# A change to a kernel

A Trainium2 kernel in raw Bass. Each change is traced through the code before it is run; then its result is given, and at the end why.

## The inputs

From the reference program:

~~~python
kernel_name = 'mk_macaron_d1_jaxref_r8_d0baf5'
~~~

The reference program's inputs, by name, type and shape:

~~~text
L0_attn_x: float32 [4, 1024, 128]
L0_attn_w_q12: float32 [128, 256]
L0_attn_w_k12: float32 [128, 256]
L0_attn_w_v: float32 [128, 128]
L0_attn_lambda_q1: float32 [128]
L0_attn_lambda_k1: float32 [128]
L0_attn_lambda_q2: float32 [128]
L0_attn_lambda_k2: float32 [128]
L0_ffn_Wr: float32 [8, 128]
L0_ffn_br: float32 [8]
L0_ffn_W1: float32 [8, 512, 128]
L0_ffn_b1: float32 [8, 512]
L0_ffn_W2: float32 [8, 128, 512]
L0_ffn_b2: float32 [8, 128]
L0_ffn_gamma: float32 [128]
L0_ffn_beta: float32 [128]
~~~

## The kernel

This version passes the check below. Parts that the changes do not touch are left out, as marked.

~~~python
import concourse.bass as bass
from concourse import mybir
import itertools
from contextlib import ExitStack
F32 = mybir.dt.float32
F32R = mybir.dt.float32r
I32 = mybir.dt.int32
ALU = mybir.AluOpType
ACT = mybir.ActivationFunctionType
AX_X = mybir.AxisListType.X
PE, DVE, ACTE = mybir.EngineType.PE, mybir.EngineType.DVE, mybir.EngineType.Activation
P = 128
# ... lines 13 to 15 left out
    def then(self, ins):
        ins.then_inc(self.sem, 1)
        self.n += 1
        self.eng.wait_ge(self.sem, self.n)
def macaron_kernel(nc, x_in, w_q12, w_k12, w_v, lq1, lk1, lq2, lk2, Wr, br, W1, b1, W2, b2, gamma, beta, out):
    BATCHES, S, D = x_in.shape
    E, F, _ = W1.shape
    TB = S // P
# ... lines 24 to 26 left out
    PAIRS = 2 * TB
    GB = BATCHES // 2
    GN = GB * S
    REGION = GN + P
# ... lines 31 to 34 left out
    EPS = 1e-5
    SCALE = float(D) ** -0.25
    LAMBDA_INIT = 0.8
    OUT_GAIN = (1.0 - LAMBDA_INIT) ** -2
    QG = 4
# ... lines 40 to 44 left out
    with ctx:
        def sb(name, cols, dt=F32, parts=P):
            return ctx.enter_context(nc.sbuf_tensor(name, [parts, cols], dt))
        def sem(name):
            return ctx.enter_context(nc.semaphore(name))
        banks = ctx.enter_context(nc.psum_tensor("banks", [P, 8 * 512], F32))
        def bank(i, a=0, b=512):
            return banks[:, i * 512 + a:i * 512 + b]
# ... lines 53 to 63 left out
        wv = sb("wv", D)
        ident, ones, upper = sb("ident", P), sb("ones", P), sb("upper", P)
        lamv, lamp, lame, nlam = sb("lamv", 4), sb("lamp", 2), sb("lame", 2), sb("nlam", 1)
        nhalf, minus = sb("nhalf", TB), sb("minus", 1)
        st_x, st_r = sb("st_x", TB * 6), sb("st_r", TB * 6)
# ... lines 69 to 84 left out
        shift = sb("shift", 2 * E)
        sidx = sb("sidx", GSLOTS, parts=1)
        block_at = sb("block_at", SLOTS, I32, parts=1)
        row_of = sb("row_of", SLOTS, I32, parts=1)
        padrows = sb("padrows", ROW)
        xn = [sb(f"xn{i}", TB * D) for i in range(2)]
        sum_r = sb("sum_r", TB * D)
        xnTh, xnTl = sb("xnTh", S, F32R), sb("xnTl", S, F32R)
# ... lines 93 to 108 stand in the diff
        zat = [0]
        def lent_z(n):
            zat[0] += n
            return zb[0:1, zat[0] - n:zat[0]]
# ... lines 113 to 133 stand in the diff
            "rows_copied", "tgtT_ps", "tgtT_sb", "logits_ps", "lg_read", "gap_ready", "gap_exp", "cnt_ready",
# ... lines 135 to 141 stand in the diff
        counts_ready = sem("counts_ready")
        found_rows = sem("found_rows")
        cc_ready = sem("cc_ready")
# ... lines 145 to 163 left out
        def staged(T, c, n=1):
            return w1s[:, T % 2 * F + c * P:T % 2 * F + (c + n) * P]
        def hT_at(T, c):
            return bank(2 + 2 * (T % 2) + 2 * c // FC, c % (FC // 2) * P, (c % (FC // 2) + 1) * P)
        def hT_of(T, c):
# ... lines 169 to 176 stand in the diff
        rs, nm = ([t[:, i * TB:(i + 1) * TB] for i in range(LN)] for t in (rss, nms))
        blocks_v = blocks[:, :].rearrange("p (e c) -> p e c", e=E)
        dest_v = dest[:, :].rearrange("p (t k) -> p t k", k=2)
        assert BATCHES == 4
# ... lines 181 to 190 left out
        def expert_offset(eng, s):
            _, values = nc.values_load_multi_w_load_instructions(
# ... lines 193 to 201 left out
        GROUPS = TB // QG
# ... lines 203 to 211 left out
        LAST_AT, LAST_BY = GSLOTS + 9, 9
        def halves_of(tiles):
            return range(tiles * TB // 2, (tiles + 1) * TB // 2)
# ... lines 215 to 224 left out
        def _(sp):
            for b in range(BATCHES):
                sp.dma_start(x[:, b * TB * D:(b + 1) * TB * D], x_v[b]).then_inc(x_loaded[b], 16)
            sp.dma_start(raw1.rearrange("f (g d) -> f g d", d=D), W1.rearrange("e (c f) d -> f (e c) d", f=P)).then_inc(w_loaded, 16)
            sp.dma_start(raw2.rearrange("d (e f) -> d e f", e=E), W2.rearrange("e d f -> d e f")).then_inc(w_loaded, 16)
            sp.dma_start(qkw[:, 0:2 * D], w_q12).then_inc(small_loaded, 16)
            sp.dma_start(qkw[:, 2 * D:4 * D], w_k12).then_inc(small_loaded, 16)
            sp.dma_start(wv[:, :], w_v).then_inc(small_loaded, 16)
            for i, l in enumerate((lq1, lk1, lq2, lk2)):
                sp.dma_start(lamv[:, i:i + 1], l.rearrange("(d a) -> d a", a=1)).then_inc(small_loaded, 16)
            sp.dma_start(gammab[:, :], gamma.partition_broadcast(P)).then_inc(small_loaded, 16)
            sp.dma_start(betab[:, :], beta.partition_broadcast(P)).then_inc(small_loaded, 16)
            sp.dma_start(blocks_v[:, :, B2_AT:BLOCK], b2.partition_broadcast(P)).then_inc(small_loaded, 16)
            sp.wait_ge(masks_made, 1)
            for g in range(2):
                sp.dma_start(rows[g][E * REGION:, :], padrows[:, :]).then_inc(pads_sent, 16)
            def pad(g, e):
                at = sp.value_load(carry_i[0:1, g * E + e:g * E + e + 1], min_val=0, max_val=E * REGION)
                sp.dma_start(rows[g][bass.ds(at, P), :], padrows[:, :]).then_inc(pads_sent, 16)
            def group_ready(p, g):
                sp.wait_ge(table_ready, 2 * p + g + 1)
                sp.wait_ge(pads_sent, 16 * (2 + E * (2 * p + g + 1)))
                for par in range(2):
                    sp.wait_ge(rows_sent[par], 16 * PAIRS * (2 * p + g + 1))
            def load(p, s):
                T, g = SLOTS * p + s, s // GSLOTS
                r = T % RING
                at = sp.value_load(row_of[0:1, s:s + 1], min_val=0, max_val=E * REGION)
                if T >= RING:
                    wait_apart(sp, (xT_ps, T - RING + 1))
                if T >= RING and p:
                    wait_apart(sp, y_gone(T))
                sp.dma_start(xt[:, r * ROW:(r + 1) * ROW], rows[g][bass.ds(at, P), :]).then_inc(xt_loaded[r], 16)
            def write_y(s):
                r = s % RING
                wait_apart(sp, (y_sb, s + 1))
                sp.dma_start(yrows[s // GSLOTS][s % GSLOTS * P:(s % GSLOTS + 1) * P, :], ys[:, r * D:(r + 1) * D]).then_inc(y_written[r], 16)
            def all_sent(g):
                for r in range(RING):
                    sp.wait_ge(y_sent[r], sent(SLOTS + GSLOTS * (g + 1), r) - sent(SLOTS, r))
            def pads(p, g):
                sp.wait_ge(counts_ready, 2 * p + g + 1)
# ... lines 267 to 270 left out
            sp.wait_ge(wT_ps, 2 * E)
            for s in range(SLOTS):
                if s == RING:
                    sp.wait_ge(counts_ready, 2)
# ... lines 275 to 280 left out
                    write_y(s - Y_BEHIND)
            for s in range(SLOTS - Y_BEHIND, SLOTS):
                write_y(s)
# ... lines 284 to 290 stand in the diff
                if 30 <= s < 30 + E:
                    pad(1, s - 30)
                if s == GSLOTS:
                    group_ready(1, 1)
                load(1, s)
                if s == GSLOTS + RING - 1:
                    all_sent(0)
                    for b in range(GB):
                        sp.dma_start(zs[b][:, :], results_v[b]).then_inc(zs_loaded[b], 16)
            all_sent(1)
            for b in range(GB, BATCHES):
                for h in range(2):
                    c = slice(h * TB * D, (h + 1) * TB * D)
                    sp.dma_start(zs[b][:, c], results_v[b][:, c]).then_inc((zs_loaded[b], zs_rest[b - GB])[h], 16)
            for b in range(GB):
                sp.wait_ge(x_done, b + 1)
                sp.dma_start(out_v[b], x[:, b * TB * D:(b + 1) * TB * D]).then_inc(stored, 16)
            for i in range(2 * GB):
                sp.wait_ge(x_done, GB + i + 1)
                c = slice(i % 2 * TB * D // 2, (i % 2 + 1) * TB * D // 2)
                sp.dma_start(out_v[GB + i // 2][:, c], x[:, (GB + i // 2) * TB * D:][:, c]).then_inc(stored, 16)
            sp.wait_ge(stored, 16 * 3 * GB)
        @block.gpsimd
        def _(pool):
# ... lines 315 to 336 left out
            def rstd(n, tiles=range(TB)):
                c = slice(tiles[0], tiles[-1] + 1)
                rs_n, nm_n = rs[n % LN][:, c], nm[n % LN][:, c]
                wait_apart(pool, (ln_stats, n + 1))
# ... lines 341 to 343 left out
                pool.tensor_scalar(nm_n, nm_n, -1.0, 0.0, ALU.mult, ALU.add).then_inc(ln_rstd, 1)
            def scatter(p, b, pieces=range(2 * TB)):
                if pieces[0] == 0:
                    wait_apart(pool, (slots_ready, BATCHES * p + b + 1), (rows_copied, BATCHES * p + b + 1))
                for i in pieces:
                    j, k = i // 2, i % 2
                    pool.indirect_dma_start(rows[b // GB], bass.IndirectOffsetOnAxis(slot_v[:, b, j, k:k + 1], 0),
                                            rows_of(p, b)[:, j, k, :], None).then_inc(rows_sent[b % 2], 16)
            def gather(b, pieces):
                for i in pieces:
# ... lines 354 to 358 left out
                    pool.indirect_dma_start(zb[:, i * D:(i + 1) * D], None, yrows[b // GB],
                                            bass.IndirectOffsetOnAxis(slot[:, b * PAIRS + i:b * PAIRS + i + 1], 0)).then_inc(z_loaded[i // TB], 16)
# ... lines 361 to 363 left out
            def send(s):
                T = SLOTS + s
                r = T % RING
                wait_apart(pool, (y_sb, T + 1))
                pool.indirect_dma_start(results, bass.IndirectOffsetOnAxis(xt_v[:, r, D:ROW].bitcast(I32), 0),
# ... lines 369 to 379 stand in the diff
                scatter(0, b)
            for s in range(SLOTS):
                wait_apart(pool, (y_sb, s + 1))
                if s < PAIRS:
                    i = 2 * s % PAIRS
                    scatter(0, GB + s // TB, range(i, i + 2))
# ... lines 386 to 396 left out
            def ratio(b, i):
                c = slice(i, i + 1)
                wait_apart(pool, (p_ready, 2 * (TB * b + i) + 2))
                steps.then(pool.tensor_tensor(cc[:, c], l2[:, c], minus[:, :], ALU.pow))
                pool.tensor_scalar(cc[:, c], cc[:, c], l1[:, c], nlam[:, 0:1], ALU.mult, ALU.mult).then_inc(cc_ready, 1)
            n = BATCHES + 2
# ... lines 403 to 415 stand in the diff
                        rstd(n)
                        n += 1
                    if b < 2 and 1 <= i:
                        gather(b + 2, range(16 * (i - 1) // 7, 16 * i // 7))
                    if b == 2 and i >= 6:
                        scatter(1, 0, range(3 * (i - 6), 3 * (i - 5)))
                    if b == 3 and i < 3:
# ... lines 423 to 433 stand in the diff
                    rstd(n)
                if ROWS_AT <= s < ROWS_AT + TB:
                    i = 2 * (s - ROWS_AT)
                    scatter(1, BATCHES - 1, range(i, i + 2))
# ... lines 438 to 442 left out
        def _(act):
# ... lines 444 to 446 left out
            def weights(experts):
                for g in experts:
                    act.wait_ge(wT_ps, 2 * g + 1)
                    act.activation(blocks_v[:, g, 0:F], bank(g % 2), ACT.Copy).then_inc(w1_sb, 1)
            def normalise(dst, src, n, tiles=range(TB)):
                act.wait_ge(ln_rstd, n + 1)
                for j in tiles:
                    ins = act.activation(dst(j), src[:, j * D:(j + 1) * D], ACT.Identity, scale=rs[n % LN][:, j:j + 1], bias=nm[n % LN][:, j:j + 1])
                return ins
            def make_rows(p, b, n, tiles=range(TB)):
                if p:
                    act.wait_ge(rows_sent[b % 2], 16 * PAIRS * (BATCHES // 2 + b // 2))
                ins = normalise(lambda j: rows_of(p, b)[:, j, 0, 0:D], x[:, b * TB * D:(b + 1) * TB * D], n, tiles)
# ... lines 460 to 466 stand in the diff
                act.wait_ge(rows_ready, BATCHES * p + b + 1)
                rb = rows_of(p, b)[:, :, 0, 0:D]
                act.activation(rows_of(p, b)[:, :, 1, 0:D], rb, ACT.Copy)
                act.activation(tgt[:, b * TB * D:(b + 1) * TB * D].rearrange("p (j d) -> p j d", j=TB), rb, ACT.Copy).then_inc(rows_copied, 1)
            def copy_tgtT(a, i):
                act.wait_ge(tgtT_ps, 2 * a + i + 1)
                act.activation(tgtT[:, i * 512:(i + 1) * 512], bank(rows_bank(a)), ACT.Copy).then_inc(tgtT_sb, 1)
            def gap(a):
                act.wait_ge(gap_ready, a + 1)
                act.activation(ex[:, :], ex[:, :], ACT.Exp).then_inc(gap_exp, 1)
            def copy_xT(T):
# ... lines 478 to 480 left out
                act.activation(xT_of(T), bank(0, 0, P), ACT.Copy).then_inc(xT_sb, 1)
            def stage_w1(T, at):
                if T >= 2:
                    act.wait_ge(hT_ps, 2 * T - 2)
                act.activation(staged(T, 0, FC), blocks[:, bass.ds(at, F)], ACT.Copy).then_inc(w1_sb, 1)
# ... lines 486 to 501 left out
            def copy_xnT(b):
                act.wait_ge(xnT_ps, b + 1)
                act.activation(xnTh[:, :], banks[:, 4 * 512:6 * 512], ACT.Copy).then_inc(xnTh_sb, 1)
            def copy_xm(b):
# ... lines 506 to 527 stand in the diff
                    pp, ll = ((p1[t % 3], l1), (p2[t % 2], l2))[m]
# ... lines 529 to 534 stand in the diff
                                   bias=nb[:, 2 * i + m:2 * i + m + 1], scale=1.0,
                                   accum_out=ll[:, i:i + 1]).then_inc(p_ready, 1)
                last, after = b > 0, b < BATCHES - 1
                a = BATCHES + b - 1
                for i in range(TB):
                    if last and not after and i == 6:
                        copy_tgtT(a, 0)
# ... lines 542 to 549 stand in the diff
                            copy_tgtT(a, 1)
                    probabilities(i, 0)
                    if after and i == TB - 1:
                        copy_xnT(b + 1)
# ... lines 554 to 591 stand in the diff
                if f >= GB and tiles[0]:
                    act.wait_ge(zs_rest[f - GB], 16)
                for j in tiles:
                    c = (f * TB + j) * 2
                    ins = act.activation(sums[f][:, j * D:(j + 1) * D], zs[f][:, 2 * j * D:(2 * j + 1) * D], ACT.Copy, scale=wts[:, c:c + 1])
                if tiles[-1] == TB - 1 or f >= GB:
                    ins.then_inc(weighted, 1)
            def rescale(f, tiles):
                n = 4 * BATCHES + (f if f < GB else 2 * f - GB + tiles[0] * 2 // TB)
                ins = normalise(lambda j: sums[f][:, j * D:(j + 1) * D], sums[f], n, tiles)
                if tiles[-1] == TB - 1 or f >= GB:
                    ins.then_inc(scaled, 1)
# ... lines 604 to 609 left out
            for b in range(BATCHES):
# ... lines 611 to 623 left out
                if b == 1:
                    act.wait_ge(lam_ps, 1)
                    act.activation(lame[:, :], bank(3, 2 * D, 2 * D + 2), ACT.Exp).then_inc(lam_exp, 1)
            n = BATCHES + 1
            act.wait_ge(table_ready, 2)
            for s in range(-2, SLOTS):
                step(0, s)
                if MERGE_AT + 25 <= s < MERGE_AT + 29:
                    j = 2 * (s - MERGE_AT - 25)
# ... lines 633 to 649 stand in the diff
                if s in (TURN_AT, TURN_AT + 1):
                    copy_tgtT(a, s - TURN_AT)
                if s == TURN_AT + 3:
                    copy_rows(1, b)
                if s == CHOOSE_AT + 3:
                    gap(a)
                if s == GSLOTS - 1:
                    act.wait_ge(table_ready, 4)
                for f in range(GB):
# ... lines 659 to 661 left out
                    scale = s - LAST_AT - 18 - LAST_BY * f
# ... lines 663 to 672 left out
        def _(pe):
# ... lines 674 to 677 left out
            def router_weights():
# ... lines 679 to 681 left out
                pe.transpose(bank(4, E, E + E * FC), b1r, ident[0:E * FC, 0:E * FC]).then_inc(wr_ps, 1)
# ... lines 683 to 696 left out
            def turn_rows(a, i):
# ... lines 698 to 700 left out
                elif a:
                    pe.wait_ge(tgtT_sb, 2 * a)
                    if rows_bank(a) == 7:
                        pe.wait_ge(slots_ready, a)
# ... lines 705 to 707 left out
            def logits(a):
                pe.wait_ge(tgtT_sb, 2 * a + 2)
                if a >= BATCHES:
                    pe.wait_ge(slots_ready, a)
                elif a >= 2:
                    pe.wait_ge(slots_ready, a - 1)
                lo = bank(route_bank(a), 0, G).rearrange("p (e t) -> p e t", e=E)
                for j in range(TB):
                    ins = pe.matmul(lo[:, :, j], tgtT[:, j * P:(j + 1) * P], wrT[:, :], start=True, stop=True)
                ins.then_inc(logits_ps, 1)
            def prefix(a):
                pe.wait_ge(cnt_ready, a + 1)
                pe.wait_ge(lg_read, a + 1)
                pe.matmul(bank(route_bank(a), 0, G), upper[:, :], cnt[:, :], start=True, stop=True)
                pe.matmul(bank(route_bank(a), G, 2 * G), ones[:, :], cnt[:, :], start=True, stop=True).then_inc(prefix_ps, 1)
            def turn_x(T):
# ... lines 724 to 727 left out
                pe.transpose(bank(0, 0, P), xt_v[:, r, 0:D], ident[:, :]).then_inc(xT_ps, 1)
# ... lines 729 to 752 left out
                    second(t, w_at.pop(s))
            def turn_xn(b):
                pe.wait_ge(xn_ready, b + 1)
# ... lines 756 to 762 stand in the diff
                pe.wait_ge(xnTl_sb, b + 1)
                for m in range(4):
                    if b:
                        pe.wait_ge(p_ready, 2 * TB * b - 1 + m // 2)
                    c, h = slice((m // 2) * D, (m // 2 + 1) * D), slice((m % 2) * 512, (m % 2 + 1) * 512)
                    three(bank(m), Mh[:, c], Ml[:, c], xnTh[:, h], xnTl[:, h]).then_inc(xm_ps, 1)
            def scores(b, i):
                for m in range(2):
                    if i:
                        pe.wait_ge(p_ready, 2 * (TB * b + i) + m - 1)
                    for h in range(2):
# ... lines 774 to 776 left out
                        c, k = slice(m * S + i * P, m * S + (i + 1) * P), slice(h * 512, (h + 1) * 512)
                        ins = three(bank(2 * m + h), xmh[:, c], xml[:, c], xnTh[:, k], xnTl[:, k])
                    ins.then_inc(s_ps, 1)
            def turn(b, i):
                t = TB * b + i
# ... lines 782 to 809 stand in the diff
                a = BATCHES + b - 1
                for i in range(TB):
                    if i == TB - 1:
                        turn(b, i - 2)
                    scores(b, i)
                    if b > 1 and i == 0:
# ... lines 816 to 852 stand in the diff
                turn_rows(0, i)
            logits(0)
            for b in range(BATCHES):
# ... lines 856 to 866 left out
                if b == 1:
                    pe.wait_ge(lam_in, 1)
                    pe.wait_ge(w2_sb, E)
                    pe.matmul(bank(3, 2 * D, 2 * D + 2), ones[:, :], lamp[:, :], start=True, stop=True).then_inc(lam_ps, 1)
# ... lines 871 to 882 left out
            pe.wait_ge(slots_ready, BATCHES)
            pe.wait_ge(table_ready, 2)
            for s in range(-2, SLOTS):
                step(0, s)
            turn_xn(0)
# ... lines 888 to 902 stand in the diff
                    pe.wait_ge(table_ready, 4)
                step(1, s)
                if s == TURN_AT + 2:
                    logits(a)
                if s == CHOOSE_AT + 3:
                    prefix(a)
        @block.vector
        def _(dve):
# ... lines 911 to 917 left out
            def small_weights():
# ... lines 919 to 922 left out
                dve.tensor_tensor(lamp[:, 1:2], lamv[:, 2:3], lamv[:, 3:4], ALU.mult).then_inc(lam_in, 1)
            def weights(experts):
                for g in experts:
                    dve.wait_ge(wT_ps, 2 * g + 2)
                    dve.tensor_copy(blocks_v[:, g, W2_AT:W2_AT + F], bank(2 + g % 2)).then_inc(w2_sb, 1)
# ... lines 928 to 931 left out
            def linked(ins):
                ins.then_inc(dve_step, 1)
                steps.n += 1
                wait_apart(dve, (dve_step, steps.n))
            def tile_stats(st, src, tiles=range(TB)):
                for j in tiles:
                    ins = dve.bn_stats(st[:, j * 6:(j + 1) * 6], src(j))
                return ins
            def batch_stats(st, n):
                for j in range(TB):
                    ins = dve.bn_aggr(mv[n % LN][:, j, :], st[:, j * 6:(j + 1) * 6])
                ins.then_inc(ln_stats, 1)
            def x_tile(b):
                return lambda j: x[:, (b * TB + j) * D:(b * TB + j + 1) * D]
            def sum_tile(j):
                return sum_r[:, j * D:(j + 1) * D]
            def x_stats(b, n):
                if n:
                    dve.wait_ge(ln_stats, n)
                linked(tile_stats(st_x, x_tile(b)))
                batch_stats(st_x, n)
            def read_logits(a):
                dve.wait_ge(logits_ps, a + 1)
                dve.tensor_tensor(by_expert(lg), bank(route_bank(a), 0, G).rearrange("p (e t) -> p e t", e=E), over_tiles(brb), ALU.add).then_inc(lg_read, 1)
            def choose(a):
                dve.wait_ge(lg_read, a + 1)
                for m, oh in ((m1, oh1), (m2, oh2)):
                    steps.then(dve.tensor_reduce(m[:, :], by_tile(lg), AX_X, ALU.max))
                    steps.then(dve.tensor_tensor(by_tile(eq), by_tile(lg), over_experts(m), ALU.is_equal))
                    yield
                    steps.then(dve.tensor_tensor(eq[:, :], eq[:, :], first[:, :], ALU.mult))
                    steps.then(dve.tensor_reduce(kk[:, :], by_tile(eq), AX_X, ALU.max))
                    yield
                    steps.then(dve.tensor_tensor(by_tile(oh), by_tile(eq), over_experts(kk), ALU.is_equal))
                    if oh is oh1:
                        steps.then(dve.scalar_tensor_tensor(lg[:, :], oh1[:, :], -3.0e38, lg[:, :], ALU.mult, ALU.add))
                        yield
                dve.tensor_tensor(cnt[:, :], oh1[:, :], oh2[:, :], ALU.add).then_inc(cnt_ready, 1)
                dve.tensor_tensor(ex[:, :], m2[:, :], m1[:, :], ALU.subtract).then_inc(gap_ready, 1)
                yield
            def place(a, b):
                par, p = b % 2, a // BATCHES
                if p:
                    dve.wait_ge(rows_sent[par], 16 * PAIRS * (a // 2))
# ... lines 976 to 998 left out
                dve.tensor_copy(slot[:, b * PAIRS:(b + 1) * PAIRS], sf).then_inc(slots_ready, 1)
                yield
            def at_once(pieces):
                for _ in pieces:
                    pass
# ... lines 1004 to 1115 left out
            def center(n, r, tiles=range(TB)):
                dve.wait_ge(ln_stats, n + 1)
# ... lines 1118 to 1127 left out
            def first_merge(n):
                pairs = [range(j, j + 2) for j in range(0, TB, 2)]
                for h in range(2):
                    half = pairs[h * len(pairs) // 2:(h + 1) * len(pairs) // 2]
# ... lines 1132 to 1172 left out
            def last_sums(b, n):
# ... lines 1174 to 1181 left out
                dve.wait_ge(ln_stats, n)
# ... lines 1183 to 1189 left out
            def half_sums(b, h, n):
                tiles = halves_of(h)
# ... lines 1192 to 1195 left out
                dve.wait_ge(ln_stats, n)
# ... lines 1197 to 1199 left out
                ins.then_inc(ln_stats, 1)
            def half_add(b, h):
                r, xb = sums[b][:, columns(0, h, 2)], x[:, columns(b, h, 2)]
                dve.wait_ge(scaled, BATCHES + GB + 2 * (b - GB) + h)
                rq = r.rearrange("p (j d) -> p j d", d=D)
                steps.then(dve.tensor_tensor(rq, rq, gammab[:, :].unsqueeze(1).broadcast_to([P, TB // 2, D]), ALU.mult))
                dve.tensor_tensor(xb, xb, r, ALU.add).then_inc(x_done, 1)
            def last_add(b):
                dve.wait_ge(scaled, BATCHES + b)
# ... lines 1209 to 1215 left out
            def xnT_rest(b):
                dve.wait_ge(xnTh_sb, b + 1)
                dve.tensor_tensor(xnTl[:, :], banks[:, 4 * 512:6 * 512], xnTh[:, :].bitcast(F32), ALU.subtract).then_inc(xnTl_sb, 1)
            def xm_rest(b):
                for m in range(4):
                    h = slice(m * 512, (m + 1) * 512)
                    dve.wait_ge(xmh_sb, 4 * b + m + 1)
                    dve.tensor_tensor(xml[:, h], bank(m), xmh[:, h].bitcast(F32), ALU.subtract).then_inc(xml_sb, 1)
            def add_values(b, g):
                dve.wait_ge(so_ready, GROUPS * b + g + 1)
# ... lines 1226 to 1232 stand in the diff
                def maxima(i):
                    for m in range(2):
                        c = slice(2 * i + m, 2 * i + m + 1)
                        dve.wait_ge(s_ps, 2 * (TB * b + i) + m + 1)
                        dve.tensor_reduce(nb[:, c], banks[:, 2 * m * 512:(2 * m + 2) * 512], AX_X, ALU.max, negate=True).then_inc(nb_ready, 1)
# ... lines 1238 to 1245 stand in the diff
                a = BATCHES + b - 1
                for i in range(TB):
                    maxima(i)
                    if i:
# ... lines 1250 to 1262 stand in the diff
                        linked(merge_tiles(b + 1, halves_of(1)))
                        batch_stats(st_r, n)
# ... lines 1265 to 1276 stand in the diff
                        at_once(table(0))
# ... lines 1278 to 1283 stand in the diff
                if not after:
                    at_once(place(a, b - 1))
                    add_values(b, 0)
                return n
            for b in range(2):
                dve.wait_ge(x_loaded[b], 16)
                x_stats(b, b)
# ... lines 1291 to 1294 left out
            for b in range(BATCHES):
# ... lines 1296 to 1301 left out
                if b == 2:
                    minus_lambda()
                    dve.wait_ge(qkT_ps, 1)
                    dve.tensor_copy(qkwT[:, :], bank(4)).then_inc(qkT_sb, 1)
# ... lines 1306 to 1308 left out
            dve.scalar_tensor_tensor(Ml[:, :], bank(3, 0, 2 * D), SCALE, Mh[:, :].bitcast(F32), ALU.mult, ALU.subtract).then_inc(M_sb, 1)
# ... lines 1310 to 1366 left out
            add_centered(3, n + 3, sums[3], halves_of(1)).then_inc(x_done, 1)
# ... lines 1368 to 1388 left out
~~~

## The check

Each version is built for the chip and then run in the instruction-level simulator with its race detector on. The run must end, and the outputs must be finite and agree with the reference within bounds. A version can fail by a data race, a semaphore race, a deadlock, NaN or inf, wrong values, a read of memory that it has not written, or a refusal by the build. The simulator fills memory that was never written with NaN and refuses most reads of bytes that still belong to an earlier tile.

## Change 1, to the kernel above

~~~diff
--- before.py
+++ after.py
@@ -93,16 +93,19 @@
         tgtT = sum_r
         xmh, xml = sb("xmh", 2 * S, F32R), sb("xml", 2 * S, F32R)
         qkw, qkwT = xn[0][:, 0:4 * D], xn[0][:, 4 * D:8 * D]
-        scratch = sb("scratch", 5 * S + 2 * TB * QG * P)
+        scratch = sb("scratch", 13 * S)
         p1 = [scratch[:, i * S:(i + 1) * S] for i in range(3)]
         p2 = [scratch[:, (3 + i) * S:(4 + i) * S] for i in range(2)]
-        dT = [scratch[:, 5 * S + g * TB * QG * P:5 * S + (g + 1) * TB * QG * P] for g in range(2)]
+        ATT = 13 * S // 2
+        dT = [scratch[:, ATT + i * S:ATT + (i + 1) * S] for i in range(2)]
+        osb, osq, xnT = (scratch[:, ATT + i * S:ATT + (i + 1) * S] for i in range(2, 5))
+        xnb, vb = xn
         at = [0]
         def lent(n):
             at[0] += n
             return scratch[:, at[0] - n:at[0]]
         xt, xT, w1s, hT, ys = lent(RING * ROW), lent(2 * P), lent(2 * F), lent(2 * F), lent(RING * D)
-        assert at[0] <= 2 * E * F
+        assert at[0] <= ATT
         more_rows = scratch[:, 2 * E * F:2 * E * F + 2 * TB * 2 * ROW]
         raw1, raw2 = scratch[:, 0:E * F], scratch[:, E * F:2 * E * F]
         zb = sb("zb", PAIRS * D)
@@ -113,21 +116,20 @@
         cmp1, after, found = zb[:, 0:E * GT], lent(PAIRS * E), lent(PAIRS)
         zat[0] = E * GT
         cmp2 = lent_z(GSLOTS * E)
-        assert at[0] <= 2 * E * F
+        assert at[0] <= ATT
         eidf, offf, roff = lent_z(GSLOTS), lent_z(GSLOTS), lent_z(GSLOTS)
         zs = [zb, xmh[:, :].bitcast(F32), xml[:, :].bitcast(F32), scratch[:, 0:PAIRS * D]]
-        sums = [sum_r, xn[0], xn[1], scratch[:, 5 * S + (2 * TB * QG - TB) * P:]]
+        sums = [sum_r, xn[0], xn[1], scratch[:, 12 * S:13 * S]]
         nb = sb("nb", 2 * TB)
         l1, l2 = sb("l1", TB), sb("l2", TB)
-        r1, cc = sb("r1", TB), sb("cc", TB)
-        oT = [t[:, 0:QG * P] for t in dT]
+        cc = sb("cc", TB)
         ss, so = sb("ss", TB), sb("so", TB)
         (router_loaded, router_ready, w_loaded, small_loaded, masks_made, pool_step, dve_step, wT_ps, w1_sb, w2_sb, wr_ps,
          lam_in, lam_ps, lam_exp, ln_stats, ln_rstd, rows_ready, rows_copied, tgtT_ps, tgtT_sb, logits_ps, lg_read,
          gap_ready, gap_exp, cnt_ready, prefix_ps, slots_ready, table_ready, pads_sent,
          xT_ps, xT_sb, hT_ps, hT_sb, y_ps, y_sb,
          z_used, xn_ready, xnT_ps, xnTh_sb, xnTl_sb, qkT_ps, qkT_sb, M_ps, M_sb, xm_ps, xmh_sb, xml_sb,
-         s_ps, nb_ready, p_ready, diff_ready, dT_ps, dT_sb, oT_ps, oT_sb, o_ps, values_added, beta_added,
+         s_ps, nb_ready, p_ready, diff_ready, dT_ps, dT_sb, xnT_sb, v_ps, v_sb, o_ps, o_sb, values_added, beta_added,
          ss_ready, so_ready, weighted, scaled, x_done, stored) = (sem(n) for n in (
             "router_loaded", "router_ready", "w_loaded", "small_loaded", "masks_made", "pool_step", "dve_step", "wT_ps",
             "w1_sb", "w2_sb", "wr_ps", "lam_in", "lam_ps", "lam_exp", "ln_stats", "ln_rstd", "rows_ready",
@@ -135,7 +137,7 @@
             "prefix_ps", "slots_ready", "table_ready", "pads_sent", "xT_ps", "xT_sb",
             "hT_ps", "hT_sb", "y_ps", "y_sb", "z_used", "xn_ready",
             "xnT_ps", "xnTh_sb", "xnTl_sb", "qkT_ps", "qkT_sb", "M_ps", "M_sb", "xm_ps", "xmh_sb", "xml_sb",
-            "s_ps", "nb_ready", "p_ready", "diff_ready", "dT_ps", "dT_sb", "oT_ps", "oT_sb", "o_ps",
+            "s_ps", "nb_ready", "p_ready", "diff_ready", "dT_ps", "dT_sb", "xnT_sb", "v_ps", "v_sb", "o_ps", "o_sb",
             "values_added", "beta_added", "ss_ready", "so_ready", "weighted", "scaled", "x_done", "stored"))
         zs_loaded = [sem(f"zs_loaded{b}") for b in range(BATCHES)]
         zs_rest = [sem(f"zs_rest{b}") for b in range(GB, BATCHES)]
@@ -169,8 +171,6 @@
             return hT[:, (T % 2 * FC + c) * P:(T % 2 * FC + c + 1) * P]
         def y_at(T):
             return bank((6, 1)[T % 2], 0, D)
-        def values_bank(b, g):
-            return 7 if (b, g) == (BATCHES - 1, GROUPS - 1) else 6
         def rows_of(p, b):
             return row_places[b % 2 if p else b]
         mv = [mvs[:, i * 2 * TB:(i + 1) * 2 * TB].rearrange("p (j c) -> p j c", c=2) for i in range(LN)]
@@ -284,7 +284,6 @@
             pads(1, 0)
             group_ready(1, 0)
             sp.wait_ge(dT_ps, TB * BATCHES)
-            sp.wait_ge(ss_ready, GROUPS * (BATCHES - 1) + 1)
             for s in range(SLOTS):
                 if s == 30:
                     sp.wait_ge(counts_ready, 4)
@@ -369,11 +368,12 @@
                                         ys[:, r * D:(r + 1) * D], None, bounds_check=2 * N - 1,
                                         oob_is_err=False).then_inc(y_sent[r], 16)
             def value_scale(b, g):
-                pool.wait_ge(ss_ready, GROUPS * b + g + 1)
+                pool.wait_ge(ss_ready, TB * b + (g + 1) * QG)
                 part = slice(g * QG, (g + 1) * QG)
-                steps.then(pool.tensor_scalar(so[:, part], ss[:, part], OUT_GAIN / D, OUT_GAIN * EPS, ALU.mult, ALU.add))
-                steps.then(pool.tensor_tensor(so[:, part], so[:, part], nhalf[:, 0:QG], ALU.pow))
-                pool.tensor_tensor(so[:, part], so[:, part], r1[:, part], ALU.mult).then_inc(so_ready, 1)
+                steps.then(pool.tensor_tensor(so[:, part], l1[:, part], l1[:, part], ALU.mult))
+                steps.then(pool.tensor_scalar(so[:, part], so[:, part], OUT_GAIN * EPS, 0.0, ALU.mult, ALU.add))
+                steps.then(pool.tensor_tensor(so[:, part], so[:, part], ss[:, part], ALU.add))
+                pool.tensor_tensor(so[:, part], so[:, part], nhalf[:, 0:QG], ALU.pow).then_inc(so_ready, 1)
             for b in range(BATCHES):
                 rstd(b)
             for b in range(GB):
@@ -403,13 +403,15 @@
             for b in range(BATCHES):
                 last, after = b > 0, b < BATCHES - 1
                 for i in range(TB):
+                    if i == TB - 1:
+                        value_scale(b, 0)
+                    if last and i == 2:
+                        value_scale(b - 1, 1)
                     ratio(b, i)
                     if after and i == 1:
                         rstd(n)
                         n += 1
-                    if last and i == 2 + after:
-                        value_scale(b - 1, 1)
-                    if last and i == 3 + after:
+                    if last and i == 3:
                         rstd(n)
                         n += 1
                     if after and i == 5:
@@ -423,11 +425,9 @@
                         scatter(1, 0, ((6, 7, 8), (9, 10, 11), (12, 13, 14, 15))[i])
                     if b == 3 and i >= 4:
                         scatter(1, 1, range(4 * (i - 4), 4 * (i - 3)))
-                value_scale(b, 0)
             assert n == 4 * BATCHES - 1
-            scatter(1, BATCHES - 2, range(14))
             value_scale(BATCHES - 1, 1)
-            scatter(1, BATCHES - 2, range(14, PAIRS))
+            scatter(1, BATCHES - 2)
             for s in range(SLOTS):
                 send(s)
                 if s == STATS_AT:
@@ -460,7 +460,7 @@
                 if tiles[-1] == TB - 1:
                     ins.then_inc(rows_ready, 1)
             def make_xn(b, n, tiles=range(TB)):
-                ins = normalise(lambda j: xn[b % 2][:, j * D:(j + 1) * D], x[:, b * TB * D:(b + 1) * TB * D], n, tiles)
+                ins = normalise(lambda j: xnb[:, j * D:(j + 1) * D], x[:, b * TB * D:(b + 1) * TB * D], n, tiles)
                 if tiles[-1] == TB - 1:
                     ins.then_inc(xn_ready, 1)
             def copy_rows(p, b):
@@ -506,22 +506,25 @@
                 for m in range(4):
                     act.wait_ge(xm_ps, 4 * b + m + 1)
                     act.activation(xmh[:, m * 512:(m + 1) * 512], bank(m), ACT.Copy).then_inc(xmh_sb, 1)
+            def copy_xnT_whole(b):
+                act.wait_ge(xnTl_sb, b + 1)
+                act.activation(xnT, banks[:, 4 * 512:6 * 512], ACT.Copy).then_inc(xnT_sb, 1)
+            def copy_v(b):
+                act.wait_ge(v_ps, b + 1)
+                act.activation(vb[:, :], banks[:, 4 * 512:6 * 512], ACT.Copy).then_inc(v_sb, 1)
             def dT_copy(b, i):
-                act.wait_ge(dT_ps, TB * b + i + 1)
-                if b and i % QG == 0:
-                    act.wait_ge(oT_ps, GROUPS * (b - 1) + i // QG + 1)
-                act.activation(dT[i // QG].rearrange("p (k q) -> p k q", k=TB)[:, :, (i % QG) * P:(i % QG + 1) * P],
-                               banks[:, 4 * 512:6 * 512].rearrange("p (k q) -> p k q", k=TB), ACT.Copy).then_inc(dT_sb, 1)
-            def o_copy(b, g):
-                act.wait_ge(oT_ps, GROUPS * b + g + 1)
-                act.activation(oT[g], bank(values_bank(b, g)), ACT.Copy).then_inc(oT_sb, 1)
-            def squares(b, g):
-                act.wait_ge(o_ps, GROUPS * b + g + 1)
-                for q in range(QG):
-                    i = g * QG + q
-                    ins = act.activation(oT[g][:, q * D:(q + 1) * D], bank(values_bank(b, g), q * P, (q + 1) * P), ACT.Square,
-                                         scale=r1[:, i:i + 1], accum_out=ss[:, i:i + 1])
-                ins.then_inc(ss_ready, 1)
+                t = TB * b + i
+                act.wait_ge(dT_ps, t + 1)
+                if t >= 2:
+                    act.wait_ge(o_ps, t - 1)
+                act.activation(dT[t % 2], banks[:, 4 * 512:6 * 512], ACT.Copy).then_inc(dT_sb, 1)
+            def take_o(b, i):
+                c = slice(i * D, (i + 1) * D)
+                act.wait_ge(o_ps, TB * b + i + 1)
+                if b:
+                    act.wait_ge(values_added, GROUPS * (b - 1) + i // QG + 1)
+                act.activation(osb[:, c], bank(6, 0, D), ACT.Copy)
+                act.activation(osq[:, c], bank(6, 0, D), ACT.Square, scale=(OUT_GAIN / D) ** 0.5, accum_out=ss[:, i:i + 1]).then_inc(ss_ready, 1)
             def attention(b, n):
                 def probabilities(i, m):
                     t = TB * b + i
@@ -529,6 +532,8 @@
                     act.wait_ge(nb_ready, 2 * t + m + 1)
                     if m == 0 and t >= 3:
                         act.wait_ge(dT_ps, t - 2)
+                    if m == 0 and b and i % QG == 0:
+                        act.wait_ge(so_ready, GROUPS * (b - 1) + i // QG + 1)
                     if m == 1 and t >= 2:
                         act.wait_ge(diff_ready, t - 1)
                     act.activation(pp, banks[:, 2 * m * 512:(2 * m + 2) * 512], ACT.Exp,
@@ -542,8 +547,6 @@
                     if b == 0 and i == 0:
                         for r in range(RING):
                             act.wait_ge(y_written[r], sent(SLOTS, r))
-                    if last and not after and i == 2:
-                        o_copy(b - 1, 1)
                     if i == TB - 1:
                         dT_copy(b, i - 2)
                         if not after:
@@ -554,38 +557,44 @@
                     probabilities(i, 1)
                     if last and i == 0:
                         dT_copy(b - 1, TB - 1)
-                    if last and i == 2 + after:
-                        squares(b - 1, 1)
+                        take_o(b - 1, TB - 2)
+                    if last and i == 1:
+                        take_o(b - 1, TB - 1)
+                    if i == 1:
+                        copy_v(b)
                     if 2 <= i < TB - 1:
                         dT_copy(b, i - 2)
-                    if last and after and i == 2:
-                        o_copy(b - 1, 1)
+                    if 3 <= i:
+                        take_o(b, i - 3)
                     if b > 1 and i == 1:
                         copy_rows(1, b - 2)
                     if b > 1 and i == choose_tile(b) + 1:
                         gap(a - 1)
-                    if after and i == 2:
-                        normalise(lambda j: sum_r[:, j * D:(j + 1) * D], sum_r, n).then_inc(scaled, 1)
-                    if last and after and i == 5:
-                        make_rows(1, b - 1, n + after)
+                    if after and i in (2, 3):
+                        ins = normalise(lambda j: sum_r[:, j * D:(j + 1) * D], sum_r, n, halves_of(i - 2))
+                        if i == 3:
+                            ins.then_inc(scaled, 1)
+                    if last and after and i in (4, 5):
+                        make_rows(1, b - 1, n + 1, halves_of(i - 4))
                     if last and not after and i == 4:
                         make_rows(1, b - 1, n)
                     if after and i == 6:
                         make_xn(b + 1, n + after + last)
                 if after:
-                    o_copy(b, 0)
+                    copy_xnT_whole(b + 1)
                     if last:
                         copy_tgtT(a, 0)
                     copy_xm(b + 1)
-                    squares(b, 0)
-                else:
-                    o_copy(b, 0)
-                    gap(a)
-                    squares(b, 0)
-                    copy_rows(1, b - 1)
+                dT_copy(b, TB - 2)
+                take_o(b, TB - 3)
                 if last and after:
                     copy_tgtT(a, 1)
-                dT_copy(b, TB - 2)
+                if not after:
+                    gap(a)
+                    dT_copy(b, TB - 1)
+                    copy_rows(1, b - 1)
+                    take_o(b, TB - 2)
+                    take_o(b, TB - 1)
                 return n + 2 * after + last
             def weigh(f, tiles):
                 act.wait_ge(zs_loaded[f], 16)
@@ -633,17 +642,13 @@
                     make_xn(0, n, range(j, j + 2))
             copy_xnT(0)
             copy_xm(0)
+            copy_xnT_whole(0)
             n += 1
             for b in range(BATCHES):
                 n = attention(b, n)
             b, a = BATCHES - 1, 2 * BATCHES - 1
-            dT_copy(b, TB - 1)
             for s in range(-2, SLOTS):
                 step(1, s)
-                if s == -2:
-                    o_copy(b, 1)
-                if s == 0:
-                    squares(b, 1)
                 if s in (STATS_AT + 5, STATS_AT + 6):
                     j = 4 * (s - STATS_AT - 5)
                     make_rows(1, b, n, range(j, j + 4))
@@ -756,7 +761,7 @@
                 if b:
                     pe.wait_ge(dT_sb, TB * b - 2)
                 for t in range(TB):
-                    ins = pe.transpose(bank(4 + t // 4, (t % 4) * P, (t % 4 + 1) * P), xn[b % 2][:, t * D:(t + 1) * D], ident[:, :])
+                    ins = pe.transpose(bank(4 + t // 4, (t % 4) * P, (t % 4 + 1) * P), xnb[:, t * D:(t + 1) * D], ident[:, :])
                 ins.then_inc(xnT_ps, 1)
             def multiply_M(b):
                 pe.wait_ge(xnTh_sb, b + 1)
@@ -782,28 +787,28 @@
                 pe.wait_ge(diff_ready, t + 1)
                 if t:
                     pe.wait_ge(dT_sb, t)
+                if i == 0:
+                    pe.wait_ge(v_sb, b + 1)
                 if i == TB - 2 and b < BATCHES - 1:
-                    pe.wait_ge(xnTh_sb, b + 2)
                     pe.wait_ge(xnTl_sb, b + 2)
+                    pe.wait_ge(xnT_sb, b + 2)
                 for k in range(TB):
                     ins = pe.transpose(bank(4 + k // 4, (k % 4) * P, (k % 4 + 1) * P), p1[t % 3][:, k * P:(k + 1) * P], ident[:, :])
                 ins.then_inc(dT_ps, 1)
-            def values(b, g, half):
-                if half == 0:
-                    pe.wait_ge(dT_sb, TB * b + (g + 1) * QG)
-                    if values_bank(b, g) == 7:
-                        pe.wait_ge(slots_ready, BATCHES + b)
-                    elif GROUPS * b + g:
-                        pe.wait_ge(values_added, GROUPS * b + g)
-                for k in range(half * TB // 2, (half + 1) * TB // 2):
-                    ins = pe.matmul(bank(values_bank(b, g)), xn[b % 2][:, k * D:(k + 1) * D], dT[g][:, k * QG * P:(k + 1) * QG * P],
-                                    start=(k == 0), stop=(k == TB - 1))
-                if half:
-                    ins.then_inc(oT_ps, 1)
-            def multiply_Wv(b, g):
-                pe.wait_ge(oT_sb, GROUPS * b + g + 1)
-                for q in range(QG):
-                    ins = pe.matmul(bank(values_bank(b, g), q * P, (q + 1) * P), oT[g][:, q * P:(q + 1) * P], wv[:, :], start=True, stop=True)
+            def multiply_Wv(b):
+                pe.wait_ge(xnT_sb, b + 1)
+                if b:
+                    pe.wait_ge(dT_sb, TB * b)
+                for k in range(TB):
+                    ins = pe.matmul(bank(4 + k // 4, k % 4 * P, (k % 4 + 1) * P), xnT[:, k * P:(k + 1) * P], wv[:, :], start=True, stop=True)
+                ins.then_inc(v_ps, 1)
+            def values(b, i):
+                t = TB * b + i
+                pe.wait_ge(dT_sb, t + 1)
+                if t:
+                    pe.wait_ge(ss_ready, t)
+                for k in range(TB):
+                    ins = pe.matmul(bank(6, 0, D), dT[t % 2][:, k * P:(k + 1) * P], vb[:, k * D:(k + 1) * D], start=(k == 0), stop=(k == TB - 1))
                 ins.then_inc(o_ps, 1)
             def attention(b):
                 last, after = b > 0, b < BATCHES - 1
@@ -816,37 +821,39 @@
                         logits(a - 1)
                     if last and i == 0:
                         turn(b - 1, TB - 1)
+                        values(b - 1, TB - 2)
                     if last and i == 1:
-                        values(b - 1, 1, 0)
-                    if last and i == 1 + after:
-                        values(b - 1, 1, 1)
-                    if last and i == 2 + after:
-                        multiply_Wv(b - 1, 1)
+                        values(b - 1, TB - 1)
+                    if i == 1:
+                        multiply_Wv(b)
                     if b > 1 and i == choose_tile(b) + 1:
                         prefix(a - 1)
                     if 2 <= i < TB - 1:
                         turn(b, i - 2)
+                    if 3 <= i < TB - 1:
+                        values(b, i - 3)
                     if last and not after and i == 5:
                         turn_rows(a, 0)
-                    if i == 6:
-                        values(b, 0, 0)
                     if last and not after and i == 6:
                         turn_rows(a, 1)
                 if after:
                     turn_xn(b + 1)
-                    values(b, 0, 1)
+                else:
+                    logits(a)
+                values(b, TB - 4)
                 if last and after:
                     turn_rows(a, 0)
-                if not after:
-                    logits(a)
-                    values(b, 0, 1)
-                    prefix(a)
                 if after:
                     multiply_M(b + 1)
-                multiply_Wv(b, 0)
+                turn(b, TB - 2)
+                values(b, TB - 3)
                 if last and after:
                     turn_rows(a, 1)
-                turn(b, TB - 2)
+                if not after:
+                    prefix(a)
+                    turn(b, TB - 1)
+                    values(b, TB - 2)
+                    values(b, TB - 1)
             router_weights()
             pe.wait_ge(router_ready, 1)
             for i in range(2):
@@ -888,15 +895,9 @@
             multiply_M(0)
             for b in range(BATCHES):
                 attention(b)
-            b, a = BATCHES - 1, 2 * BATCHES - 1
-            turn(b, TB - 1)
-            values(b, 1, 0)
+            a = 2 * BATCHES - 1
             pe.wait_ge(table_ready, 3)
             for s in range(-2, SLOTS):
-                if s == -1:
-                    values(b, 1, 1)
-                if s == 0:
-                    multiply_Wv(b, 1)
                 if s in (TURN_AT, TURN_AT + 1):
                     turn_rows(a, s - TURN_AT)
                 if s == GSLOTS - 2:
@@ -1226,7 +1227,7 @@
                 for q in range(QG):
                     i = g * QG + q
                     xi = x_tile(b)(i)
-                    ins = dve.scalar_tensor_tensor(xi, bank(values_bank(b, g), q * P, (q + 1) * P), so[:, i:i + 1], xi, ALU.mult, ALU.add)
+                    ins = dve.scalar_tensor_tensor(xi, osb[:, i * D:(i + 1) * D], so[:, i:i + 1], xi, ALU.mult, ALU.add)
                 ins.then_inc(values_added, 1)
                 dve.wait_ge(values_added, GROUPS * b + g + 1)
             def attention(b, n):
@@ -1238,8 +1239,6 @@
                 def difference(i):
                     c = slice(i, i + 1)
                     dve.wait_ge(cc_ready, TB * b + i + 1)
-                    if i % QG == QG - 1:
-                        dve.reciprocal(r1[:, i - QG + 1:i + 1], l1[:, i - QG + 1:i + 1])
                     pp = p1[(TB * b + i) % 3]
                     dve.scalar_tensor_tensor(pp, p2[i % 2], cc[:, c], pp, ALU.mult, ALU.add).then_inc(diff_ready, 1)
                 last, after = b > 0, b < BATCHES - 1
@@ -1250,13 +1249,8 @@
                         difference(i - 1)
                     if after and i == TB - 1:
                         xnT_rest(b + 1)
-                    if not after and i == TB - 1:
-                        read_logits(a)
-                        at_once(choose(a))
                     if b > 1 and i == 0:
                         read_logits(a - 1)
-                    if last and i == 0:
-                        add_values(b - 1, 0)
                     if after and i == 0:
                         merge_tiles(b + 1, halves_of(0))
                     if after and i == 1:
@@ -1265,12 +1259,17 @@
                         n += 1
                     if b > 1 and i == choose_tile(b):
                         at_once(choose(a - 1))
-                    if after and i == 3:
+                    if last and i == 2:
+                        add_values(b - 1, 0)
+                        dve.wait_ge(ln_stats, n)
+                        tile_stats(st_x, x_tile(b - 1), halves_of(0))
+                    if last and i == 3:
+                        add_values(b - 1, 1)
+                        linked(tile_stats(st_x, x_tile(b - 1), halves_of(1)))
+                        batch_stats(st_x, n)
+                        n += 1
+                    if after and i == 4:
                         merge_add(b + 1)
-                    if last and i == 3 + after:
-                        add_values(b - 1, 1)
-                        x_stats(b - 1, n)
-                        n += 1
                     if b > 1 and i == place_tile(b):
                         at_once(place(a - 1, b - 2))
                     if b == BATCHES - 1 and i == 4:
@@ -1278,6 +1277,9 @@
                     if after and i == 5:
                         x_stats(b + 1, n)
                         n += 1
+                    if not after and i == TB - 1:
+                        read_logits(a)
+                        at_once(choose(a))
                 if after:
                     xm_rest(b + 1)
                 difference(TB - 1)
~~~

### Trace

1. Hunks in order.
- Scratch: same tensor, now `13 * S` columns, `ATT = 13*S//2`; dT becomes two S-wide slots, then osb, osq, xnT; `xnb, vb = xn`. The `lent` bound becomes ATT.
- `sums[3]` is respelled; r1 and oT go; semaphores xnT_sb, v_ps, v_sb, o_sb replace oT_ps, oT_sb.
- `values_bank` goes; SP loses its ss_ready wait.
- Pool: new `value_scale` arithmetic, and new positions for it, `rstd` and scatter.
- ACT: `make_xn` into xnb; copy_xnT_whole, copy_v, take_o; dT_copy per tile; a so_ready wait in probabilities; reordered loop and tail.
- PE: `multiply_Wv` makes v in banks 4 and 5; `values` accumulates one tile in bank 6; turn's waits change; tail reordered.
- DVE: add_values reads osb; reciprocal removed; stats split in halves; read_logits and merge_add move.

2. Sizes. `banks[:, 4 * 512:6 * 512]` fills an S-wide tile, so S = 1024, TB = 8, D = P = 128, F = 512, GROUPS = 2. Old scratch: 5120 + 2·8·4·128 = 13312 = 13·1024, no growth. ATT = 6656; dT 6656–8703, osb 8704–9727, osq 9728–10751, xnT 10752–11775. sums[3] begins at 5120 + 56·128 = 12288 = 12S, unchanged. The two name lists for semaphores line up entry by entry; the total rises by two.

3. Does `assert at[0] <= ATT` hold? The visible pieces are RING·(ROW+D) + 256 + 1024 + 1024 + PAIRS·E + PAIRS. With E = 8 this is 2448 plus the ring term, leaving 4208. RING and ROW are left out; a ring of 16 with ROW slightly over 128 takes about 4130. It probably holds, but no printed line settles it.

4. Scratch overlaps. more_rows begins at 2·E·F and lies under dT, osb and xnT. Is xnT(0), written before attention, ahead of the scatter DMAs of first-pass rows? `group_ready(p, g)` waits `rows_sent[par]` for 16·PAIRS·2 on both parities before the second group's loads; ACT's `step(0, s)` depends on those loads and precedes `copy_xnT_whole(0)`. Ordered. The second FFN's lent buffers lie below 6656, outside osb, which add_values(3,1) still reads. SP's remaining `sp.wait_ge(dT_ps, TB * BATCHES)` = 32 follows the last transpose of p1; p2's last read precedes diff_ready 32. The dropped ss_ready wait guarded the old dT, which has moved off those bytes.

5. Banks 4 and 5. copy_xnT, DVE's xnT_rest (waits xnTh_sb), then copy_xnT_whole (waits xnTl_sb): no two readers meet. multiply_Wv(0) waits xnT_sb 1. multiply_Wv(b) also waits dT_sb 8b, the copy of turn(b-1,7), issued at i = 0. turn(b,0) at i = 2 waits v_sb b+1. turn(b,6) waits xnTl_sb and xnT_sb b+2; the removed xnTh_sb wait is implied, since xnTl follows it. turn_xn(b+1) waits dT_sb 8(b+1)-2, the copy of tile 5. All users are chained.

6. vb and xnb. copy_v(b) overwrites vb that values(b-1,7) read: PE issues values(b-1,7) before multiply_Wv(b) at i = 1, the TensorE page of the Trainium skill says matmuls complete in program order, and copy_v waits v_ps b+1. make_xn(b+1) at i = 6 overwrites xnb, whose only reader turn_xn(b) was awaited by copy_xnT(b) through xnT_ps. One buffer suffices.

7. Bank 6 and dT slots. values(t) waits dT_sb t+1 and ss_ready t, so take_o(t-1) has read the bank. The increment sits on the Square, after the Copy on a strict FIFO engine. dT_copy(t) waits o_ps t-1, so values(t-2), the slot's last reader, is finished. At the end, t = 31: o_ps 30. Does FFN step(1) write bank 6 through y_at before take_o(3,7)? The printed ACT order puts `step(1, s)` after attention's tail, so copy_xT and its xT_sb follow take_o; PE needs xT, then hT, before y. Closed on order. In the old attention bank 6 held values while turn_rows and logits ran, so those use another bank.

8. Deadlock, middle batch. PE i = 3 runs turn(b,1), values(b,0); ACT i = 3 runs dT_copy(b,1), take_o(b,0). take_o(b,0) needs values_added 2(b-1)+1, from DVE i = 2, needing so_ready from Pool at i = 7 of b-1. take_o(b,4) needs 2(b-1)+2: DVE i = 3, Pool i = 2, ss_ready 8b, from take_o(b-1,7) at ACT i = 1, fed by values(b-1,7) at PE i = 1. No circle. At i = 7 ACT does dT_copy(b,5), probabilities(7,0), copy_xnT, probabilities(7,1), take_o(b,4); PE, after scores(7), does turn_xn then values(b,4), which needs ss_ready 8b+4 from take_o(b,3) at i = 6. copy_xnT_whole then waits DVE's xnT_rest, before copy_xm; turn(b,6) follows both. Pool's value_scale(b,0) before ratio(b,7) needs ss_ready 8b+4, already issued.

9. Last batch. ACT copies tgtT half 1 early in i = 7, so logits(6) goes; DVE's choose then feeds gap and prefix. PE: values 4, turn 6, values 5, prefix, turn 7, values 6, 7. ACT: dT_copy 6, take_o 5, gap, dT_copy 7, copy_rows, take_o 6, 7. difference(7) comes before place, so turn 7 does not wait on prefix. Pool's value_scale(3,1) waits ss_ready 32, met by take_o(3,7). The chain ends.

10. Small buffers. l1 is now read late by Pool; probabilities at i = 0 and 4 waits so_ready 2(b-1)+1 and +2, following those reads. ss and osb are rewritten by take_o only after values_added for that group. so is rewritten by value_scale(b,0) after ss_ready, which stands behind the same values_added wait. cc replaces nothing else in the printed lines.

11. Values. Old: r1·(G/D·r1²·Σo² + G·EPS)^-½; new: (Σ(√(G/D)·o)² + G·EPS·l1²)^-½, equal when r1 = 1/l1. Transposed weights [k, q] times vb [k, d] gives [q, d]; xnT block times wv gives v rows [k, d]. Since o = A·(xn·Wv), associativity holds. Each v block is a single start/stop matmul, so another block's start in that bank cancels no sum. Operands are fp32 SBUF in, PSUM out; osb and x both start at partition 0.

12. LayerNorm counters. DVE order is merge at i = 1, x(b-1) at i = 3, x(b+1) at i = 5; Pool rstd at 1, 3, 5; ACT uses n, n+1, n+2 likewise, with n alone at b = 3. The halved `normalise` signals scaled at i = 3 and merge_add waits at i = 4. st_x halves are 0–3 and 4–7, with `linked` before batch_stats. These agree.

13. Weighing. No certain or possible fault was found in the printed lines. Unseen are RING, ROW and some waits in step. The riskiest new access is PE's bank 6 write for each tile, closed by `pe.wait_ge(ss_ready, t)`; next is xnT over more_rows, closed by group_ready. The forecast is that the version passes, with the lent assert the main residue.

Verdict before the run: it passes the check (chance of passing: 85 in 100).

### Result

The version passed the check.

## Why change 1 passed

A near version failed with a data race:

~~~text
PsumBankConflict: PSUM bank conflict (core 0): Activation READ(banks) and the earlier DVE READ(banks) both use PSUM bank 4, partitions 0-31, and nothing orders them: the earlier instruction is DVE instruction #635 and engine Activation is only synchronized with DVE instructions through #633.
Prior Instruction I-21399 : DVE TensorTensor wait:S[xnTh_sb]>=2 out=[dt.float32r@xnTl_set:[[1024, 128], [1, 1024]]] in=[dt.float32@banks_set+2048:[[4096, 128], [1, 1024]], dt.float32@xnTh_set:[[1024, 128], [1, 1024]]] op=AluOpType.subtract  update:S[xnTl_sb]++1
[cut]
~~~

From that version to this one:

~~~diff
--- before.py
+++ after.py
@@ -508,5 +508,5 @@
                     act.activation(xmh[:, m * 512:(m + 1) * 512], bank(m), ACT.Copy).then_inc(xmh_sb, 1)
             def copy_xnT_whole(b):
-                act.wait_ge(xnT_ps, b + 1)
+                act.wait_ge(xnTl_sb, b + 1)
                 act.activation(xnT, banks[:, 4 * 512:6 * 512], ACT.Copy).then_inc(xnT_sb, 1)
             def copy_v(b):
~~~

The change adds a third read of banks 4 and 5. ACT's `copy_xnT` reads them, DVE's `xnT_rest` reads them after `xnTh_sb`, and the new `copy_xnT_whole` reads them again on ACT. Two reads of the same data need no data order, but they must not meet in one bank. The message states this rule, and the Trainium skill's PSUM page says that a ScalarE read beside a VectorE read of one bank and quadrant raises the collision.

The near version waited only on `act.wait_ge(xnT_ps, b + 1)`. `copy_xnT` had already passed that wait, so it ordered nothing against DVE. The message names DVE's TensorTensor I-21399, the `xnT_rest` subtract, and its `wait:S[xnTh_sb]>=2` makes it b = 1. ACT's order on DVE ended at #633, two short of #635.

Batch 0 escaped because `copy_xm(0)` stands before `copy_xnT_whole(0)`. It waits `xm_ps`, and PE's `multiply_M` issues those products after `pe.wait_ge(xnTl_sb, b + 1)`. For batch 1, `copy_xnT_whole(b + 1)` in attention with b = 0 stands before `copy_xm(b + 1)`.

Here `act.wait_ge(xnTl_sb, b + 1)` waits on the increment carried by the subtract itself, so DVE has left both banks. PE's overwrite waits `xnT_sb`. The near version was not run on a chip; where the two reads overlap there, the page predicts status 1004 and mostly wrong reads.

The trace in hindsight. The forecast was right. Step 5 decided it: "copy_xnT_whole (waits xnTl_sb): no two readers meet" is the line that the near version lacks. Step 13 nevertheless ranked bank 6 as the riskiest access.

Step 9 is false in "so turn 7 does not wait on prefix": `prefix(a)` stands directly before `turn(b, TB - 1)` in PE's queue, so turn 7 follows it. What holds is that `prefix` needs `choose`, which DVE issues before `difference(TB - 1)`.

Step 3's ring of 16 is a guess; the pass settles that the assert holds. Step 4's order for the first FFN's second group, and step 7's FFN chain and its bank for `turn_rows` and `logits`, rest on left-out lines; the pass settles them for the checker only.

To carry over. When a change adds another engine read of a PSUM bank, check that its waits cover, directly or through another engine's waits, the completion of the other engine's read of that bank, not only the write that filled it. Check each call site, since an earlier call may be ordered by a neighbour that stands later elsewhere.
